# Softmax shift rows built on chip from masks instead of by DMA, with all engine issue orders rewritten

A Trainium2 kernel in raw Bass, reviewed for correctness before it was run.

## The reference

~~~python
import numpy as np
import jax
import jax.numpy as jnp
def _softmax(x, axis=-1):
    return jax.nn.softmax(x, axis=axis)
def _gelu(x):
    return jax.nn.gelu(x, approximate=True)
def _silu(x):
    return jax.nn.silu(x)
def _sigmoid(x):
    return jax.nn.sigmoid(x)
def _layernorm(x, axis=-1, eps=1e-05):
    m = jnp.mean(x, axis=axis, keepdims=True)
    v = jnp.var(x, axis=axis, keepdims=True)
    return (x - m) / jnp.sqrt(v + eps)
def _scatter_add(tgt, idx, src, axis=0):
    return tgt.at[idx].add(src)
def _segment_sum(src, seg, n):
    return jax.ops.segment_sum(src, seg, n)
kernel_name = 'mk_xattn_seq_d1_seqx_r2_8ccbed'
def setup_inputs(seed: int=0):
    np.random.seed(seed)
    _w = jnp.asarray
    def _rec_inputs():
        import jax
        import jax.numpy as jnp
        _rk = jax.random.key(seed)
        x = -0.0002928 + 1 * jax.random.normal(jax.random.fold_in(_rk, 1), (32, 512, 512), jnp.float32)
        _lenS = 512 - jax.random.randint(jax.random.fold_in(_rk, 7), (32,), 0, max(1, 512 // 4) + 1, jnp.int32)
        _lenS2 = 512 - jax.random.randint(jax.random.fold_in(_rk, 8), (32,), 0, max(1, 512 // 4) + 1, jnp.int32)
        _ctx_1024P = jax.random.normal(jax.random.fold_in(_rk, 11), (32, 16, 512), jnp.float32)
        _ctx_1024c = jax.random.dirichlet(jax.random.fold_in(_rk, 511), 0.3 * jnp.ones((16,), jnp.float32), (32, 512))
        _ctx_1024t = jnp.einsum('bsk,bkd->bsd', _ctx_1024c, _ctx_1024P)
        _ctx_1024t = _ctx_1024t * jax.lax.rsqrt(jnp.mean(jnp.square(_ctx_1024t)) + 1e-12) * 0.953939
        ctx_1024 = 2.81802e-05 + 1.00001 * (_ctx_1024t + 0.3 * jax.random.normal(jax.random.fold_in(_rk, 611), (32, 512, 512), jnp.float32))
        return (x, ctx_1024)
    x, ctx_1024 = _rec_inputs()
    def _L0_xattn_setup():
        import jax, jax.numpy as jnp
        import numpy as np
        D_Q = 512
        D_KV = 512
        D_ATTN = 512
        NUM_HEADS = 16
        D_HEAD = D_ATTN // NUM_HEADS
        def layer_norm(x, gamma, beta, eps=1e-05):
            mu = jnp.mean(x, axis=-1, keepdims=True)
            var = jnp.var(x, axis=-1, keepdims=True)
            return (x - mu) * jax.lax.rsqrt(var + eps) * gamma + beta
        key = jax.random.key(seed)
        ks = jax.random.split(key, 10)
        B, N_q, N_kv = (4, 512, 2048)
        s_q = 1.0 / np.sqrt(D_Q)
        s_kv = 1.0 / np.sqrt(D_KV)
        s_a = 1.0 / np.sqrt(D_ATTN)
        return {'q': jax.random.normal(ks[0], (B, N_q, D_Q), jnp.float32), 'kv': jax.random.normal(ks[1], (B, N_kv, D_KV), jnp.float32), 'q_norm_g': jnp.ones((D_Q,), jnp.float32), 'q_norm_b': jnp.zeros((D_Q,), jnp.float32), 'kv_norm_g': jnp.ones((D_KV,), jnp.float32), 'kv_norm_b': jnp.zeros((D_KV,), jnp.float32), 'Wq': jax.random.normal(ks[2], (D_Q, D_ATTN), jnp.float32) * s_q, 'Wk': jax.random.normal(ks[3], (D_KV, D_ATTN), jnp.float32) * s_kv, 'Wv': jax.random.normal(ks[4], (D_KV, D_ATTN), jnp.float32) * s_kv, 'Wo': jax.random.normal(ks[5], (D_ATTN, D_Q), jnp.float32) * s_a, 'bo': jnp.zeros((D_Q,), jnp.float32)}
    _L0_xattn_all = _L0_xattn_setup()
    _L0_xattn_in = {k: v for k, v in _L0_xattn_all.items() if k in ('q_norm_g', 'q_norm_b', 'kv_norm_g', 'kv_norm_b', 'Wq', 'Wk', 'Wv', 'Wo', 'bo')}
    del _L0_xattn_all
    return {'x': x, 'ctx_1024': ctx_1024, 'L0_xattn_q_norm_g': _L0_xattn_in['q_norm_g'], 'L0_xattn_q_norm_b': _L0_xattn_in['q_norm_b'], 'L0_xattn_kv_norm_g': _L0_xattn_in['kv_norm_g'], 'L0_xattn_kv_norm_b': _L0_xattn_in['kv_norm_b'], 'L0_xattn_Wq': _L0_xattn_in['Wq'], 'L0_xattn_Wk': _L0_xattn_in['Wk'], 'L0_xattn_Wv': _L0_xattn_in['Wv'], 'L0_xattn_Wo': _L0_xattn_in['Wo'], 'L0_xattn_bo': _L0_xattn_in['bo']}
def reference(x, ctx_1024, L0_xattn_q_norm_g, L0_xattn_q_norm_b, L0_xattn_kv_norm_g, L0_xattn_kv_norm_b, L0_xattn_Wq, L0_xattn_Wk, L0_xattn_Wv, L0_xattn_Wo, L0_xattn_bo):
    import jax
    import jax.numpy as jnp
    def _L0_xattn_ref(q, kv, q_norm_g, q_norm_b, kv_norm_g, kv_norm_b, Wq, Wk, Wv, Wo, bo):
        import jax, jax.numpy as jnp
        import numpy as np
        D_Q = 512
        D_KV = 512
        D_ATTN = 512
        NUM_HEADS = 16
        D_HEAD = D_ATTN // NUM_HEADS
        def layer_norm(x, gamma, beta, eps=1e-05):
            mu = jnp.mean(x, axis=-1, keepdims=True)
            var = jnp.var(x, axis=-1, keepdims=True)
            return (x - mu) * jax.lax.rsqrt(var + eps) * gamma + beta
        B, N_q, _ = q.shape
        N_kv = kv.shape[1]
        qn = layer_norm(q, q_norm_g, q_norm_b)
        kvn = layer_norm(kv, kv_norm_g, kv_norm_b)
        Q = (qn @ Wq).reshape(B, N_q, NUM_HEADS, D_HEAD).transpose(0, 2, 1, 3)
        K = (kvn @ Wk).reshape(B, N_kv, NUM_HEADS, D_HEAD).transpose(0, 2, 1, 3)
        V = (kvn @ Wv).reshape(B, N_kv, NUM_HEADS, D_HEAD).transpose(0, 2, 1, 3)
        scores = jnp.einsum('bhqd,bhkd->bhqk', Q, K) / jnp.sqrt(jnp.float32(D_HEAD))
        attn = jax.nn.softmax(scores, axis=-1)
        ctx = jnp.einsum('bhqk,bhkd->bhqd', attn, V)
        ctx = ctx.transpose(0, 2, 1, 3).reshape(B, N_q, D_ATTN)
        out = q + jax.nn.gelu(ctx @ Wo + bo, approximate=False)
        return out
    x = _L0_xattn_ref(x, ctx_1024, L0_xattn_q_norm_g, L0_xattn_q_norm_b, L0_xattn_kv_norm_g, L0_xattn_kv_norm_b, L0_xattn_Wq, L0_xattn_Wk, L0_xattn_Wv, L0_xattn_Wo, L0_xattn_bo)
    return x
_drawn_inputs = setup_inputs
def setup_inputs(seed=0):
    import zlib
    import numpy as np
    out = dict(_drawn_inputs(seed))
    spreads = {'L0_xattn_q_norm_g': (1.0, 0.6),
     'L0_xattn_q_norm_b': (0.0, 0.76),
     'L0_xattn_kv_norm_g': (1.0, 0.2),
     'L0_xattn_kv_norm_b': (0.0, 0.1),
     'L0_xattn_bo': (0.0, 0.1)}
    factors = {}
    for name, (base, spread) in spreads.items():
        noise = np.random.default_rng([zlib.crc32(name.encode()), seed]).standard_normal(out[name].shape)
        drawn = base * np.exp(spread * noise) if base else spread * noise
        out[name] = jnp.asarray(drawn.astype(out[name].dtype))
    for name, factor in factors.items():
        out[name] = (out[name] * factor).astype(out[name].dtype)
    return out
~~~

## The kernel before

This version passed the check below.

~~~python
from contextlib import ExitStack
import concourse.bass as bass
from concourse import mybir
ALU = mybir.AluOpType
ACT = mybir.ActivationFunctionType
AX_X = mybir.AxisListType.X
F32 = mybir.dt.float32
F32R = mybir.dt.float32r
P = 128
D = 512
NC = D // P
HEADS = 16
DH = D // HEADS
NZ = D // DH
HU = P // DH
NU = HEADS // HU
KROWS = 3 * DH
SROW = KROWS
SCALE = float(DH) ** -0.5
EPS = 1e-5
PARTS = 3
OVER_BATCH = ("v", "o", "gelu", "res_add", "store", "res", "load", "ln", "la", "lv", "norm", "x", "first_res")
ORDER = {
    "pe": (
        "v*3 q k st q*2 st k st k st s*2 st z st s st v*3 pv st s*2 st o st*2 o*3 s st pv st o s*2 st*2 o s st s "
        "pv s*2 o s o s*2 o s pv m",
        "o*2 q*2 o q st*2 k*2 st k s st z st s x s st*2 x s st pv st s*2 st x*2 st pv s st s st x st s*2 st*2 pv "
        "s*2 x s x s*3 pv m",
        "x q*3 k st k st*2 k st*2 z st*2 pv s st s st s st s st s st s st s st s st s st pv s*2 pv s*5 pv m",
        "k*2 q k q st*2 q st*2 v st*2 pv st*2 s v s st s st z s st*2 s v st s*2 st v st s*2 st pv s*2 v s v s*2 "
        "pv s*2 pv m",
    ),
    "act": (
        "v st*2 q st k st*2 split st*2 v st*3 norm st gelu st*3 norm gelu st*2 gelu m shift",
        "gelu norm st q st*2 k norm st*4 x*2 st*2 norm x st x st*4 x norm*2 st*2 x*2 norm m shift x split",
        "st q st*5 k st*10 m shift split",
        "k st*7 q st*5 v st*3 v split st m shift",
    ),
    "dve": (
        "q s k ln zt zr zb cn s la s ln*2 lv la s la s lv ln s la s*4 ln lv s la s*2 ln s*3 m",
        "lv la lv q ln*2 la s k lv la zt lv s*2 lv zr s x*2 zb s*2 x s*2 x s*2 x s*6 x*2 m cn",
        "x q zt zr zb s*7 k s*2 cn s*7 m",
        "k s q s*4 zt s zr s zb s*2 cn s*7 m",
    ),
    "pool": (
        "split ln res_add ln add*2 res_add add res_add ln add*3 ln",
        "ln*4 add*6 res_add split",
        "add*4 split add*2",
        "add*6 split",
    ),
    "sp": (
        "load*6 store load*2 res rq rk store",
        "res rq rk store",
        "rk rq store first_res",
        "rq rk first_res",
    ),
}
def items(engine):
    orders = [order.split() for order in ORDER[engine]]
    early = sum(int(t.partition("*")[2] or 1) for t in orders[NU - 1] if t.partition("*")[0] == "v")
    steps, of_batch = [], {"v": early}
    for s, order in enumerate(orders):
        of_step, step = {}, []
        if s == NU - 1:
            of_batch["v"] = 0
        for token in order:
            kind, _, times = token.partition("*")
            for _i in range(int(times or 1)):
                count = of_batch if kind in OVER_BATCH else of_step
                i = count.get(kind, 0)
                count[kind] = i + 1
                if kind in ("st", "s"):
                    step.append((kind, i // NC, i % NC))
                elif engine == "pe" and kind in ("q", "k", "v", "o"):
                    step.append((kind, i // PARTS, i % PARTS))
                else:
                    step.append((kind, i, 0))
        steps.append(step)
    return steps
PLAN = {engine: items(engine) for engine in ORDER}
for _n in range(2 * NC):
    for _s in range(NU):
        if ("x", _n, 0) in PLAN["pe"][_s]:
            assert _s > 1 or PLAN["pe"][_s].index(("x", _n, 0)) > PLAN["pe"][1].index(
                ("q" if _n < NC else "k", 0, PARTS - 1))
AFTER_ST = []
for _s in range(NU):
    _last = PLAN["pe"][_s].index(("st", NC - 1, HU - 1))
    AFTER_ST.append(next(_n for _kind, _n, _part in PLAN["pe"][_s][_last:] if _kind == "pv"))
GEN = []
GEN_AT = {}
for _s in range(NU):
    for _kind, _n, _part in PLAN["pe"][_s]:
        if _part == 0 and _kind in ("v", "o", "x"):
            GEN_AT[(_kind, _n)] = len(GEN)
            GEN.append((_kind, {"v": _s // (NU - 1), "o": -1, "x": 1}[_kind], _n, 2 * NC if _kind == "x" else NC))
        if _part == 0 and _kind in ("q", "k", "m", "z"):
            _off = _s + {"q": 2, "k": 2, "m": 1, "z": -1}[_kind]
            GEN_AT[(_kind, _off % NU)] = len(GEN)
            GEN.append((_kind, _off // NU, _off % NU, NU))
assert len(GEN) % 2 == 0
def build(nc, x, ctx_in, q_g, q_b, kv_g, kv_b, wq, wk, wv, wo, bo, out):
    B = x.shape[0]
    with ExitStack() as es:
        def sb(name, shape, dt=F32):
            return es.enter_context(nc.sbuf_tensor(name, shape, dt))
        def ps(name):
            return es.enter_context(nc.psum_tensor(name, [P, D], F32))
        def sem(name):
            return es.enter_context(nc.semaphore(name))
        w_hl = {n: sb(f"w_{n}", [P, 2, NC, D], F32R) for n in "qkvo"}
        q_stack = sb("q_stack", [P, 2, HU, D], F32R)
        k_stack = sb("k_stack", [P, 2, HU, D], F32R)
        q_nat = sb("q_nat", [P, 2, D], F32R)
        k_nat = sb("k_nat", [P, 2, D], F32R)
        xt = {"x": sb("xT", [P, 2, NC, D], F32R), "c": sb("cT", [P, 2, NC, D], F32R)}
        v_sb = sb("v_sb", [P, NC, D])
        probs = sb("probs", [P, NC, HU, D])
        ctx_hl = sb("ctx_hl", [P, 2, NU, D], F32R)
        ctx_n = sb("ctx_n", [P, D])
        tok = sb("tok", [P, 2 * NC, D])
        res = sb("res", [P, 2, D])
        act_out = sb("act_out", [P, D])
        rows = sb("rows", [P, 2 * P], F32R)
        bias_rows = sb("bias_rows", [P, D], F32R)
        bias_pick = sb("bias_pick", [P, P], F32R)
        z_inv = sb("z_inv", [P, NZ])
        ident = sb("ident", [P, P])
        ones = sb("ones", [P, DH])
        maxes = sb("maxes", [P, 2, HU * NC])
        stats = sb("stats", [P, 8, 6])
        moments = sb("moments", [P, 8, 2])
        neg_shift = sb("neg_shift", [P, 8])
        var_eps = sb("var_eps", [P, 8])
        neg_mean = sb("neg_mean", [P, 8])
        spare = sb("spare", [P, 8])
        rstd = sb("rstd", [P, 8])
        minus_half = sb("minus_half", [P, 1])
        bias_q = sb("bias_q", [P, NU])
        bias_k = sb("bias_k", [P, NU])
        bias_nat = sb("bias_nat", [P, 3, NU])
        norm_cols = sb("norm_cols", [P, 4, NC])
        score = [ps(f"score{i}") for i in range(NC)]
        ctx_ps = [ps(f"ctx{i}") for i in range(2)]
        gen = [ps(f"gen{i}") for i in range(2)]
        full = {k: sem(f"{k}_in_psum") for k in "vomzxqk"}
        free = {k: sem(f"{k}_out_of_psum") for k in "vomzxqk"}
        st_full = sem("st_full")
        s_full = sem("s_full")
        exp_done = sem("exp_done")
        max_done = sem("max_done")
        pv_done = sem("pv_done")
        q_hi = sem("q_hi")
        k_hi = sem("k_hi")
        x_hi = sem("x_hi")
        m_hi = sem("m_hi")
        stack_used = sem("stack_used")
        q_stacked = sem("q_stacked")
        k_stacked = sem("k_stacked")
        shift_rows = sem("shift_rows")
        pool_added = sem("pool_added")
        ctx_read = sem("ctx_read")
        ctx_hi = sem("ctx_hi")
        ctx_split = sem("ctx_split")
        res_loaded = [sem(f"res_loaded{i}") for i in range(2)]
        act_out_free = sem("act_out_free")
        stored = [sem(f"stored{i}") for i in range(2)]
        tile_loaded = [sem(f"tile_loaded{i}") for i in range(8)]
        ln_stats = sem("ln_stats")
        ln_aggr = sem("ln_aggr")
        ln_var = sem("ln_var")
        ln_rstd = sem("ln_rstd")
        ln_done = sem("ln_done")
        ln_shift = sem("ln_shift")
        z_inverted = sem("z_inverted")
        z_spread = sem("z_spread")
        consts = sem("consts")
        w_loaded = sem("w_loaded")
        cols_loaded = sem("cols_loaded")
        bias_mm = sem("bias_mm")
        bias_cols = sem("bias_cols")
        bias_placed = sem("bias_placed")
        bo_mm = sem("bo_mm")
        bo_row = sem("bo_row")
        bo_hi = sem("bo_hi")
        bo_lo = sem("bo_lo")
        bo_placed = sem("bo_placed")
        w_scaled = sem("w_scaled")
        w_hi = sem("w_hi")
        w_ready = sem("w_ready")
        x_v = x.rearrange("b (i p) d -> (b i) p d", p=P)
        c_v = ctx_in.rearrange("b (i p) d -> (b i) p d", p=P)
        out_v = out.rearrange("b (i p) d -> (b i) p d", p=P)
        def known(b):
            return isinstance(b, int)
        def raw(ap):
            return ap.bitcast(F32)
        def valid(b):
            return not known(b) or 0 <= b < B
        def wait(eng, s, value):
            assert known(value) or value.min_val > 0
            if not known(value) or value > 0:
                eng.wait_ge(s, value)
        def unit(b, s, off):
            return b + (s + off) // NU, (s + off) % NU
        def gen_at(kind, n):
            return gen[GEN_AT[(kind, n)] % 2]
        def gen_bank(eng, b, kind, n):
            back = GEN_AT[(kind, n)] - 2
            while back > -3 * len(GEN):
                kind2, off, n2, per = GEN[back % len(GEN)]
                b2 = b + off + back // len(GEN)
                if valid(b2):
                    wait(eng, free[kind2], b2 * per + n2 + 1)
                    break
                back -= 2
            return gen_at(kind, n)
        def by_head(name, ap):
            return ap.rearrange("p (u j d) -> p u j d", j=HU, d=DH) if name in "qk" else ap
        def by_dim(name, ap):
            return ap.rearrange("p (u d j) -> p u j d", j=HU, d=DH) if name in "qk" else ap
        def all_batches(eng, batch):
            batch(-1)
            batch(0)
            with eng.Fori(1, B - 1) as b:
                batch(b)
            batch(B - 1)
            batch(B)
        block = es.enter_context(nc.Block())
        @block.sync
        def _(sp):
            for n, w in enumerate((wo, wq, wk, wv)):
                sp.dma_start(probs[:, n], w.rearrange("(c p) n -> p c n", p=P)).then_inc(w_loaded, 16)
            sp.wait_ge(bias_cols, 3)
            for n, dst in enumerate((bias_q, bias_k)):
                for j in range(HU):
                    sp.dma_start(dst[j:P - HU + j + 1:HU, :],
                                 bias_nat[DH * j:DH * (j + 1), n, :]).then_inc(bias_placed, 16)
            sp.wait_ge(bo_lo, 1)
            sp.wait_ge(consts, 9)
            for part in range(2):
                sp.dma_start(raw(bias_rows[part:part + 1, :]), raw(k_nat[0:1, part, :])).then_inc(bo_placed, 16)
            def load_tile(b, i):
                if valid(b - 1):
                    wait(sp, full["x"], 8 * (b - 1) + i + 1)
                src = x_v[NC * b + i] if i < NC else c_v[NC * b + i - NC]
                sp.dma_start(tok[:, i, :], src).then_inc(tile_loaded[i], 16)
            def load_residual(b, i):
                sp.dma_start(res[:, i % 2, :], x_v[NC * b + i]).then_inc(res_loaded[i % 2], 16)
            def restack(u, nat, stack, parts, done):
                for third, part in enumerate(parts):
                    sp.dma_start(raw(stack[DH * third:DH * (third + 1), u % 2, :, :]),
                                 raw(nat[:, part, :])).then_inc(done, 16)
            def batch(b):
                for s in range(NU):
                    b1, u1 = unit(b, s, 1)
                    b2, u2 = unit(b, s, 2)
                    for kind, n, part in PLAN["sp"][s]:
                        if kind == "load" and valid(b + 1):
                            load_tile(b + 1, n)
                        if kind in ("rq", "rk") and valid(b2):
                            which = kind[1]
                            wait(sp, free[which], NU * b2 + u2 + 1)
                            wait(sp, stack_used, NU * b2 + u2 + 1)
                            if which == "q":
                                restack(u2, q_nat, q_stack, (0, 0, 1), q_stacked)
                            else:
                                restack(u2, k_nat, k_stack, (0, 1, 0), k_stacked)
                        if kind == "res" and valid(b - 1):
                            wait(sp, stored[n], 16 * (2 * (b - 1) + 1))
                            load_residual(b - 1, 2 + n)
                        if kind == "first_res" and valid(b):
                            wait(sp, stored[n], 16 * (2 * b))
                            load_residual(b, n)
                        if kind == "store" and valid(b - 1):
                            wait(sp, act_out_free, 4 * (b - 1) + n + 2)
                            sp.dma_start(out_v[NC * (b - 1) + n], res[:, n % 2, :]).then_inc(stored[n % 2], 16)
            all_batches(sp, batch)
            for i in range(2):
                sp.wait_ge(stored[i], 16 * 2 * B)
        @block.gpsimd
        def _(pool):
            pool.memset(ident[:], 0.0).then_inc(consts, 1)
            pool.memset(ones[:], 1.0).then_inc(consts, 1)
            pool.memset(minus_half[:], -0.5).then_inc(consts, 1)
            pool.memset(raw(bias_rows[:]), 0.0).then_inc(consts, 1)
            pool.memset(raw(bias_pick[:]), 0.0).then_inc(consts, 1)
            pool.memset(raw(rows[:]), 0.0).then_inc(consts, 1)
            pool.memset(act_out[:], 0.0).then_inc(act_out_free, 1)
            pool.wait_ge(consts, 6)
            pool.wait_ge(act_out_free, 1)
            pool.memset(raw(k_stack[SROW:SROW + 2, :, :, :]), 1.0).then_inc(consts, 1)
            pool.memset(raw(bias_pick[0:2, :]), 1.0).then_inc(consts, 1)
            pool.wait_ge(consts, 8)
            pool.affine_select(out=ident[:], in_=ident[:], compare_op=ALU.not_equal, fill=1.0, base=0,
                               pattern=[[-1, P]], channel_multiplier=1).then_inc(consts, 1)
            def add(t, n):
                c, half = n // 2, n % 2
                heads = slice(HU // 2 * half, HU // 2 * (half + 1))
                wait(pool, exp_done, 16 * t + HU * (c + 1) + 2 * (half + 1))
                wait(pool, pv_done, 4 * t + c + 2)
                if c > 0:
                    wait(pool, pool_added, 6 * t + n - 1)
                pool.tensor_tensor(probs[:, c + 1, heads], probs[:, c + 1, heads], probs[:, c, heads],
                                   ALU.add).then_inc(pool_added, 1)
            def batch(b):
                for s in range(NU):
                    bp, up = unit(b, s, -1)
                    for kind, n, part in PLAN["pool"][s]:
                        if kind == "add" and valid(b):
                            add(NU * b + s, n)
                        if kind == "ln" and valid(b + 1):
                            k = 8 * (b + 1) + n
                            wait(pool, ln_var, k + 1)
                            wait(pool, ln_done, k - 7)
                            pool.tensor_tensor(rstd[:, n:n + 1], var_eps[:, n:n + 1], minus_half[:],
                                               ALU.pow).then_inc(ln_rstd, 1)
                            wait(pool, ln_rstd, k + 1)
                            pool.tensor_tensor(neg_shift[:, n:n + 1], neg_mean[:, n:n + 1], rstd[:, n:n + 1],
                                               ALU.mult).then_inc(ln_shift, 1)
                        if kind == "res_add" and valid(b - 1):
                            wait(pool, free["o"], 4 * (b - 1) + n + 1)
                            wait(pool, res_loaded[n % 2], 16 * (2 * (b - 1) + n // 2 + 1))
                            pool.tensor_tensor(res[:, n % 2], res[:, n % 2], act_out[:], ALU.add).then_inc(act_out_free, 1)
                        if kind == "split" and valid(bp):
                            wait(pool, ctx_hi, NU * bp + up + 1)
                            pool.tensor_tensor(ctx_hl[:, 1, up], ctx_n[:], raw(ctx_hl[:, 0, up]),
                                               ALU.subtract).then_inc(ctx_split, 1)
            all_batches(pool, batch)
        @block.scalar
        def _(act):
            for n, col in enumerate((q_g, q_b, kv_g, kv_b)):
                act.dma_start(norm_cols[:, n, :], col.rearrange("(c p) -> p c", p=P),
                              allow_slow_non_contiguous=True).then_inc(cols_loaded, 16)
            act.dma_start(ctx_n[0:1, :], bo.rearrange("(a n) -> a n", a=1)).then_inc(cols_loaded, 16)
            act.wait_ge(w_loaded, 16 * 4)
            for n, name in enumerate("oqkv"):
                for c in range(NC):
                    if n > 0:
                        act.wait_ge(w_scaled, NC * (n - 1) + c + 1)
                    act.activation(by_dim(name, w_hl[name][:, 0, c, :]), by_head(name, probs[:, n, c, :]),
                                   ACT.Identity).then_inc(w_hi, 1)
            act.wait_ge(bo_row, 1)
            act.activation(k_nat[0:1, 0, :], ctx_n[0:1, :], ACT.Identity).then_inc(bo_hi, 1)
            act.wait_ge(bo_placed, 32)
            act.wait_ge(bias_placed, 16 * 2 * HU)
            def batch(b):
                for s in range(NU):
                    t = NU * b + s
                    b1, u1 = unit(b, s, 1)
                    b2, u2 = unit(b, s, 2)
                    bp, up = unit(b, s, -1)
                    for kind, n, part in PLAN["act"][s]:
                        if kind == "st" and valid(b):
                            if n < 3 and part % 2 == 0:
                                wait(act, pool_added, 6 * (t - 1) + 2 * n + part // 2 + 1)
                            if n == 3 and part == 0:
                                wait(act, full["z"], t)
                            i = HU * n + part
                            wait(act, st_full, 16 * t + i + 1)
                            act.activation(probs[:, n, part, :], score[i % 2][:], ACT.Exp,
                                           scale=SCALE).then_inc(exp_done, 1)
                        if kind == "split" and valid(bp):
                            wait(act, ctx_read, NU * bp + up + 1)
                            if up == 0:
                                wait(act, full["o"], NC * b)
                            act.activation(ctx_hl[:, 0, up, :], ctx_n[:], ACT.Identity).then_inc(ctx_hi, 1)
                        bv = b + (s == NU - 1)
                        if kind == "v" and valid(bv):
                            wait(act, full["v"], 4 * bv + n + 1)
                            wait(act, pv_done, 16 * (bv - 1) + 12 + n + 1)
                            act.activation(v_sb[:, n, :], gen_at("v", n)[:], ACT.Identity).then_inc(free["v"], 1)
                        if kind == "gelu" and valid(b - 1):
                            wait(act, full["o"], 4 * (b - 1) + n + 1)
                            wait(act, act_out_free, 4 * (b - 1) + n + 1)
                            act.activation(act_out[:], gen_at("o", n)[:], ACT.Gelu).then_inc(free["o"], 1)
                        if kind == "norm" and valid(b + 1):
                            tile = tok[:, n, :]
                            wait(act, ln_shift, 8 * (b + 1) + n + 1)
                            act.activation(tile, tile, ACT.Identity, bias=neg_shift[:, n:n + 1],
                                           scale=rstd[:, n:n + 1]).then_inc(ln_done, 1)
                        if kind == "x" and valid(b + 1):
                            wait(act, full["x"], 8 * (b + 1) + n + 1)
                            act.activation(xt["x" if n < NC else "c"][:, 0, :, P * (n % NC):P * (n % NC + 1)],
                                           gen_at("x", n)[:].rearrange("p (c n) -> p c n", c=NC),
                                           ACT.Identity).then_inc(x_hi, 1)
                        if kind == "q" and valid(b2):
                            wait(act, full["q"], NU * b2 + u2 + 1)
                            wait(act, q_stacked, 48 * (NU * b2 + u2))
                            act.activation(q_nat[:, 0, :], gen_at("q", u2)[:], ACT.Identity,
                                           bias=bias_q[:, u2:u2 + 1]).then_inc(q_hi, 1)
                        if kind == "k" and valid(b2):
                            wait(act, full["k"], NU * b2 + u2 + 1)
                            wait(act, k_stacked, 48 * (NU * b2 + u2))
                            act.activation(k_nat[:, 0, :], gen_at("k", u2)[:], ACT.Identity,
                                           bias=bias_k[:, u2:u2 + 1]).then_inc(k_hi, 1)
                        if kind == "m" and valid(b1):
                            wait(act, full["m"], NU * b1 + u1 + 1)
                            wait(act, shift_rows, 32 * (NU * b1 + u1))
                            act.activation(rows[0:HU * NC, 0:P], gen_at("m", u1)[0:HU * NC, 0:P],
                                           ACT.Identity).then_inc(m_hi, 1)
                        if kind == "shift" and valid(b1):
                            wait(act, free["m"], NU * b1 + u1 + 1)
                            for part2 in range(2):
                                act.dma_start(
                                    raw(q_stack[SROW + part2:SROW + part2 + 1, u1 % 2, :, :].rearrange(
                                        "o h (c n) -> o (h c) n", n=P)),
                                    raw(rows[0:HU * NC, P * part2:P * (part2 + 1)])).then_inc(shift_rows, 16)
            all_batches(act, batch)
        @block.vector
        def _(dve):
            dve.memset(z_inv[:], 1.0).then_inc(stack_used, 2)
            dve.wait_ge(cols_loaded, 16 * 5)
            dve.wait_ge(w_loaded, 16 * 4)
            def low_weights(n, name):
                for c in range(NC):
                    dve.wait_ge(w_hi, NC * n + c + 1)
                    dve.tensor_tensor(by_dim(name, w_hl[name][:, 1, c, :]), by_head(name, probs[:, n, c, :]),
                                      by_dim(name, raw(w_hl[name][:, 0, c, :])), ALU.subtract).then_inc(w_ready, 1)
            low_weights(0, "o")
            for n, (name, gain) in enumerate((("q", 0), ("k", 2), ("v", 2))):
                dve.wait_ge(bias_mm, n + 1)
                dve.tensor_copy(bias_nat[:, n, :], score[n][:, 0:NU]).then_inc(bias_cols, 1)
                for c in range(NC):
                    w = probs[:, n + 1, c, :]
                    dve.tensor_scalar(w, w, norm_cols[:, gain, c:c + 1], None, ALU.mult).then_inc(w_scaled, 1)
                low_weights(n + 1, name)
            dve.wait_ge(bo_mm, 1)
            dve.tensor_tensor(ctx_n[0:1, :], score[3][0:1, :], ctx_n[0:1, :], ALU.add).then_inc(bo_row, 1)
            dve.wait_ge(bo_hi, 1)
            dve.tensor_tensor(k_nat[0:1, 1, :], ctx_n[0:1, :], raw(k_nat[0:1, 0, :]), ALU.subtract).then_inc(bo_lo, 1)
            dve.wait_ge(bias_placed, 16 * 2 * HU)
            def low_part(dst, psum, hi, done, bias=None):
                if bias is None:
                    dve.tensor_tensor(dst, psum, raw(hi), ALU.subtract).then_inc(done, 1)
                else:
                    dve.scalar_tensor_tensor(out=dst, in0=psum, scalar=bias, in1=raw(hi), op0=ALU.add,
                                             op1=ALU.subtract).then_inc(done, 1)
            def batch(b):
                for s in range(NU):
                    b1, u1 = unit(b, s, 1)
                    b2, u2 = unit(b, s, 2)
                    bp, up = unit(b, s, -1)
                    t1, t2, tp = NU * b1 + u1, NU * b2 + u2, NU * bp + up
                    for kind, n, part in PLAN["dve"][s]:
                        if kind == "s" and valid(b1):
                            i = NC * n + part
                            if i == 0:
                                wait(dve, full["m"], t1 - 1)
                            wait(dve, s_full, 16 * t1 + i + 1)
                            dve.tensor_reduce(maxes[:, u1 % 2, i:i + 1], score[2 + i % 2][:], AX_X, ALU.max,
                                              negate=True).then_inc(max_done, 1)
                        if kind == "zt" and valid(bp):
                            wait(dve, full["z"], tp + 1)
                            wait(dve, ctx_split, tp)
                            dve.transpose(ctx_n[:], gen_at("z", up)[:]).then_inc(free["z"], 1)
                        if kind == "zr" and valid(bp):
                            wait(dve, free["z"], tp + 1)
                            dve.reciprocal(z_inv[:], ctx_n[:].rearrange("p (b c) -> p b c", c=DH)[:, :, 0]).then_inc(z_inverted, 1)
                        if kind == "zb" and valid(bp):
                            wait(dve, z_inverted, tp + 1)
                            dve.transpose(ctx_n[:].rearrange("p (b c) -> p b c", c=DH),
                                          z_inv[:].unsqueeze(2).to_broadcast([P, NZ, DH])).then_inc(z_spread, 1)
                        if kind == "cn" and valid(bp):
                            wait(dve, z_spread, tp + 1)
                            wait(dve, pv_done, 4 * tp + 4)
                            dve.tensor_tensor(ctx_n[:], ctx_ps[up % 2][:], ctx_n[:], ALU.mult).then_inc(ctx_read, 1)
                        if kind == "ln" and valid(b + 1):
                            wait(dve, tile_loaded[n], 16 * (b + 2))
                            dve.bn_stats(stats[:, n, :], tok[:, n, :]).then_inc(ln_stats, 1)
                        if kind == "la" and valid(b + 1):
                            k = 8 * (b + 1) + n
                            wait(dve, ln_stats, k + 1)
                            wait(dve, ln_shift, k - 7)
                            dve.memset(spare[:, n:n + 1], 0.0)
                            dve.bn_aggr(moments[:, n, :], stats[:, n, :]).then_inc(ln_aggr, 1)
                        if kind == "lv" and valid(b + 1):
                            k = 8 * (b + 1) + n
                            wait(dve, ln_aggr, k + 1)
                            wait(dve, ln_rstd, k - 7)
                            dve.tensor_scalar(var_eps[:, n:n + 1], moments[:, n, 1:2], EPS, None, ALU.add)
                            dve.tensor_scalar(neg_mean[:, n:n + 1], moments[:, n, 0:1], -1.0, None,
                                              ALU.mult).then_inc(ln_var, 1)
                        if kind == "x" and valid(b + 1):
                            src = xt["x" if n < NC else "c"]
                            cols = slice(P * (n % NC), P * (n % NC + 1))
                            wait(dve, x_hi, 8 * (b + 1) + n + 1)
                            low_part(src[:, 1, :, cols], gen_at("x", n)[:].rearrange("p (c n) -> p c n", c=NC),
                                     src[:, 0, :, cols], free["x"])
                        if kind == "q" and valid(b2):
                            wait(dve, q_hi, t2 + 1)
                            low_part(q_nat[:, 1, :], gen_at("q", u2)[:], q_nat[:, 0, :], free["q"],
                                     bias_q[:, u2:u2 + 1])
                        if kind == "k" and valid(b2):
                            wait(dve, k_hi, t2 + 1)
                            low_part(k_nat[:, 1, :], gen_at("k", u2)[:], k_nat[:, 0, :], free["k"],
                                     bias_k[:, u2:u2 + 1])
                        if kind == "m" and valid(b1):
                            wait(dve, m_hi, t1 + 1)
                            low_part(rows[0:HU * NC, P:2 * P], gen_at("m", u1)[0:HU * NC, 0:P],
                                     rows[0:HU * NC, 0:P], free["m"])
            all_batches(dve, batch)
        @block.tensor
        def _(pe):
            pe.wait_ge(consts, 9)
            pe.wait_ge(cols_loaded, 16 * 5)
            pe.wait_ge(w_loaded, 16 * 4)
            for n, shift in enumerate((1, 3, 3)):
                for u in range(NU):
                    for c in range(NC):
                        mm = pe.matmul(score[n][:, u:u + 1], probs[:, n + 1, c, P * u:P * (u + 1)],
                                       norm_cols[:, shift, c:c + 1], start=(c == 0), stop=(c == NC - 1))
                mm.then_inc(bias_mm, 1)
            pe.wait_ge(bias_cols, 3)
            for u in range(NU):
                mm = pe.matmul(score[3][0:1, :], bias_nat[:, 2, u:u + 1], probs[:, 0, u, :], start=(u == 0),
                               stop=(u == NU - 1))
            mm.then_inc(bo_mm, 1)
            pe.wait_ge(w_ready, 16)
            pe.wait_ge(bo_placed, 32)
            def product(bank, stationary, moving, part, closed=True):
                hs, hm = ((0, 0), (0, 1), (1, 0))[part]
                for c in range(NC):
                    mm = pe.matmul(bank[:, :], stationary(hs, c), moving(hm, c), start=(part == 0 and c == 0),
                                   stop=(closed and part == PARTS - 1 and c == NC - 1))
                return mm
            def batch(b):
                for s in range(NU):
                    b1, u1 = unit(b, s, 1)
                    b2, u2 = unit(b, s, 2)
                    bp, up = unit(b, s, -1)
                    t, t1, t2, tp = NU * b + s, NU * b1 + u1, NU * b2 + u2, NU * bp + up
                    for kind, n, part in PLAN["pe"][s]:
                        if kind == "st" and valid(b):
                            i = HU * n + part
                            if i == 0:
                                wait(pe, shift_rows, 32 * (t + 1))
                            wait(pe, exp_done, 16 * t + i - 1)
                            pe.matmul(score[i % 2][:, :], k_stack[0:SROW + 2, s % 2, part, P * n:P * (n + 1)],
                                      q_stack[0:SROW + 2, s % 2, part, :], start=True, stop=True).then_inc(st_full, 1)
                        if kind == "s" and valid(b1):
                            i = NC * n + part
                            if i == 0:
                                wait(pe, q_stacked, 48 * (t1 + 1))
                                wait(pe, k_stacked, 48 * (t1 + 1))
                            wait(pe, max_done, 16 * t1 + i - 1)
                            pe.matmul(score[2 + i % 2][:, :], q_stack[0:KROWS, u1 % 2, n, P * part:P * (part + 1)],
                                      k_stack[0:KROWS, u1 % 2, n, :], start=True, stop=True).then_inc(s_full, 1)
                        if kind == "pv" and valid(b):
                            wait(pe, exp_done, 16 * t + 4 * n + 4)
                            if n == 0:
                                wait(pe, ctx_read, t - 1)
                            if s == 0:
                                wait(pe, free["v"], 4 * b + n + 1)
                            for j in range(HU):
                                lo = P * s + DH * j
                                mm = pe.matmul(ctx_ps[s % 2][DH * j:DH * (j + 1), :], v_sb[:, n, lo:lo + DH],
                                               probs[:, n, j, :], start=(n == 0), stop=(n == NC - 1))
                                if n == AFTER_ST[s] and j == 0:
                                    mm.then_inc(stack_used, 1)
                            mm.then_inc(pv_done, 1)
                        if kind == "z" and valid(bp):
                            bank = gen_bank(pe, b, "z", up)
                            wait(pe, pool_added, 6 * tp + 6)
                            for j in range(HU):
                                mm = pe.matmul(bank[DH * j:DH * (j + 1), :], ones[:], probs[:, 3, j, :], start=True,
                                               stop=True)
                            mm.then_inc(full["z"], 1)
                        bv = b + (s == NU - 1)
                        if kind == "v" and valid(bv):
                            bank = gen_bank(pe, b, "v", n) if part == 0 else gen_at("v", n)
                            if s == NU - 1 and n == 0 and part == 0:
                                wait(pe, free["x"], 8 * (bv + 1))
                            mm = product(bank, lambda h, c: xt["c"][:, h, c, P * n:P * (n + 1)],
                                         lambda h, c: w_hl["v"][:, h, c, :], part)
                            if part == PARTS - 1:
                                mm.then_inc(full["v"], 1)
                        if kind == "o" and valid(b - 1):
                            if n == 0 and part == 0:
                                wait(pe, ctx_split, NU * b)
                            bank = gen_bank(pe, b, "o", n) if part == 0 else gen_at("o", n)
                            product(bank, lambda h, c: ctx_hl[:, h, c, P * n:P * (n + 1)],
                                    lambda h, c: w_hl["o"][:, h, c, :], part, closed=False)
                            if part == PARTS - 1:
                                pe.matmul(bank[:, :], bias_pick[:, :], bias_rows[:, :],
                                          start=False, stop=True).then_inc(full["o"], 1)
                        if kind == "x" and valid(b + 1):
                            bank = gen_bank(pe, b, "x", n)
                            wait(pe, ln_done, 8 * (b + 1) + n + 1)
                            for c in range(NC):
                                mm = pe.matmul(bank[:, P * c:P * (c + 1)],
                                               tok[:, n, P * c:P * (c + 1)], ident[:], start=True,
                                               stop=True, is_transpose=True)
                            mm.then_inc(full["x"], 1)
                        if kind in ("q", "k") and valid(b2):
                            bank = gen_bank(pe, b, kind, u2) if part == 0 else gen_at(kind, u2)
                            if part == 0 and u2 == 0:
                                wait(pe, free["x"], 8 * b2 + (NC if kind == "q" else 2 * NC))
                            src = xt["x" if kind == "q" else "c"]
                            mm = product(bank, lambda h, c: w_hl[kind][:, h, c, P * u2:P * (u2 + 1)],
                                         lambda h, c: src[:, h, c, :], part)
                            if part == PARTS - 1:
                                mm.then_inc(full[kind], 1)
                        if kind == "m" and valid(b1):
                            bank = gen_bank(pe, b, "m", u1)
                            wait(pe, max_done, 16 * (t1 + 1))
                            pe.matmul(bank[0:HU * NC, 0:P], maxes[:, u1 % 2, :], ident[:], start=True, stop=True,
                                      is_transpose=True).then_inc(full["m"], 1)
            all_batches(pe, batch)
_INS = ["x", "ctx_1024", "L0_xattn_q_norm_g", "L0_xattn_q_norm_b", "L0_xattn_kv_norm_g", "L0_xattn_kv_norm_b",
        "L0_xattn_Wq", "L0_xattn_Wk", "L0_xattn_Wv", "L0_xattn_Wo", "L0_xattn_bo"]
def kernel(**inputs):
    import numpy as np
    import concourse.bacc as bacc
    from concourse.bass_utils import run_bass_kernel_spmd
    nc = bacc.Bacc("TRN2", target_bir_lowering=False, num_devices=1, dynamic_dma_scratch_size=1024)
    arrays, args = {}, []
    for name in _INS:
        a = np.ascontiguousarray(inputs[name])
        arrays[f"in_{name}"] = a
        args.append(nc.dram_tensor(f"in_{name}", a.shape, mybir.dt.from_np(a.dtype), kind="ExternalInput").ap())
    shape = arrays["in_x"].shape
    args.append(nc.dram_tensor("out_0", shape, F32, kind="ExternalOutput").ap())
    build(nc, *args)
    r = run_bass_kernel_spmd(nc, [arrays], core_ids=[0])
    return r.results[0]["out_0"]
~~~

## The change

The negated row maxima used to reach `q_stack` as two DMA-written rows matched by rows of ones in `k_stack`. They are now split into high and low parts before the transpose, transposed twice over into PSUM rows 64–127, and multiplied by `chunk_mask` straight into `q_stack` rows 96–127. `k_stack` rows 96–127 hold a constant head mask, so a full 128-row score matmul picks out the right head and query chunk. ScalarE and VectorE share the copy, each reading its own quadrant of the bank, and the issue orders of all engines are retuned around the shorter path.

~~~diff
--- before.py
+++ after.py
@@ -15,45 +15,47 @@
 HU = P // DH
 NU = HEADS // HU
 KROWS = 3 * DH
 SROW = KROWS
+SHIFTS = P - SROW
 SCALE = float(DH) ** -0.5
 EPS = 1e-5
 PARTS = 3
+FREED = {"m": 4}
 OVER_BATCH = ("v", "o", "gelu", "res_add", "store", "res", "load", "ln", "la", "lv", "norm", "x", "first_res")
 ORDER = {
     "pe": (
-        "v*3 q k st q*2 st k st k st s*2 st z st s st v*3 pv st s*2 st o st*2 o*3 s st pv st o s*2 st*2 o s st s "
-        "pv s*2 o s o s*2 o s pv m",
-        "o*2 q*2 o q st*2 k*2 st k s st z st s x s st*2 x s st pv st s*2 st x*2 st pv s st s st x st s*2 st*2 pv "
-        "s*2 x s x s*3 pv m",
-        "x q*3 k st k st*2 k st*2 z st*2 pv s st s st s st s st s st s st s st s st s st pv s*2 pv s*5 pv m",
-        "k*2 q k q st*2 q st*2 v st*2 pv st*2 s v s st s st z s st*2 s v st s*2 st v st s*2 st pv s*2 v s v s*2 "
-        "pv s*2 pv m",
+        "v*2 q st q v st*2 q st k*2 s k s pv z s st v st*2 v st v s st*2 s o*3 s st pv s st o s st s st o s st s "
+        "st pv s o s o s o s*2 o pv m",
+        "o*2 st o q st q*2 st k*3 s z st*2 s x s st*2 x s st s pv s st*2 x s x s st s st pv st s st s x st s st "
+        "pv s*2 x*2 s*2 m pv x",
+        "q st*2 q st q st k st*2 k st z pv st*2 s*2 k s*2 st s st s st s st s st s st s st pv s*2 pv s*4 pv m",
+        "k*2 st*2 k st*2 q*2 st v st*2 pv st q st s st s st s v st s*2 z st s*2 st v s st s st pv s*2 v s*2 v s v "
+        "s*2 pv*2 m",
     ),
     "act": (
-        "v st*2 q st k st*2 split st*2 v st*3 norm st gelu st*3 norm gelu st*2 gelu m shift",
-        "gelu norm st q st*2 k norm st*4 x*2 st*2 norm x st x st*4 x norm*2 st*2 x*2 norm m shift x split",
-        "st q st*5 k st*10 m shift split",
-        "k st*7 q st*5 v st*3 v split st m shift",
+        "st v st*2 q st k st*3 split st*2 v st gelu norm st*5 gelu st gelu norm m*2 norm*2",
+        "gelu st*3 q k st*2 x st norm x st*2 norm st x st x st*2 norm st*2 x norm st x st x m*2 split",
+        "x st*4 q st*4 k st*8 split m*2",
+        "st*3 k st*7 q st*5 v*2 st m*2 split",
     ),
     "dve": (
-        "q s k ln zt zr zb cn s la s ln*2 lv la s la s lv ln s la s*4 ln lv s la s*2 ln s*3 m",
-        "lv la lv q ln*2 la s k lv la zt lv s*2 lv zr s x*2 zb s*2 x s*2 x s*2 x s*6 x*2 m cn",
-        "x q zt zr zb s*7 k s*2 cn s*7 m",
-        "k s q s*4 zt s zr s zb s*2 cn s*7 m",
+        "q ln s la ln k zt zr zb lv cn s*2 ln la*2 s ln s*2 lv s*4 lv s ln s la*2 s lv s lv s*2 mh ml m*2",
+        "ln*2 la*2 lv ln q s lv k zt la s*2 x s lv x s*3 x s*2 x s zr s zb s x s*4 x mh ml x m*2 cn",
+        "x q zt zr zb s*9 k s cn s*6 mh ml m*2",
+        "k s*3 q s*5 zt s zr s*5 zb s*2 mh ml cn m*2",
     ),
     "pool": (
-        "split ln res_add ln add*2 res_add add res_add ln add*3 ln",
-        "ln*4 add*6 res_add split",
-        "add*4 split add*2",
+        "split ln res_add ln add*2 ln*2 res_add add res_add add*3",
+        "ln*4 add*6 split res_add",
+        "add*6 split",
         "add*6 split",
     ),
     "sp": (
-        "load*6 store load*2 res rq rk store",
-        "res rq rk store",
-        "rk rq store first_res",
-        "rq rk first_res",
+        "load*8 store res rq store rk",
+        "res rq rk store first_res",
+        "rk rq",
+        "store first_res rq rk",
     ),
 }
 def items(engine):
     orders = [order.split() for order in ORDER[engine]]
@@ -120,15 +122,17 @@
         ctx_n = sb("ctx_n", [P, D])
         tok = sb("tok", [P, 2 * NC, D])
         res = sb("res", [P, 2, D])
         act_out = sb("act_out", [P, D])
-        rows = sb("rows", [P, 2 * P], F32R)
         bias_rows = sb("bias_rows", [P, D], F32R)
         bias_pick = sb("bias_pick", [P, P], F32R)
         z_inv = sb("z_inv", [P, NZ])
         ident = sb("ident", [P, P])
         ones = sb("ones", [P, DH])
         maxes = sb("maxes", [P, 2, HU * NC])
+        max_hl = sb("max_hl", [P, P], F32R)
+        chunk_mask = sb("chunk_mask", [P, NC])
+        head_mask = sb("head_mask", [P, HU])
         stats = sb("stats", [P, 8, 6])
         moments = sb("moments", [P, 8, 2])
         neg_shift = sb("neg_shift", [P, 8])
         var_eps = sb("var_eps", [P, 8])
@@ -152,13 +156,14 @@
         pv_done = sem("pv_done")
         q_hi = sem("q_hi")
         k_hi = sem("k_hi")
         x_hi = sem("x_hi")
-        m_hi = sem("m_hi")
+        max_hi = sem("max_hi")
+        max_lo = sem("max_lo")
+        mask_made = sem("mask_made")
         stack_used = sem("stack_used")
         q_stacked = sem("q_stacked")
         k_stacked = sem("k_stacked")
-        shift_rows = sem("shift_rows")
         pool_added = sem("pool_added")
         ctx_read = sem("ctx_read")
         ctx_hi = sem("ctx_hi")
         ctx_split = sem("ctx_split")
@@ -210,9 +215,9 @@
             while back > -3 * len(GEN):
                 kind2, off, n2, per = GEN[back % len(GEN)]
                 b2 = b + off + back // len(GEN)
                 if valid(b2):
-                    wait(eng, free[kind2], b2 * per + n2 + 1)
+                    wait(eng, free[kind2], FREED.get(kind2, 1) * (b2 * per + n2 + 1))
                     break
                 back -= 2
             return gen_at(kind, n)
         def by_head(name, ap):
@@ -236,9 +241,9 @@
                 for j in range(HU):
                     sp.dma_start(dst[j:P - HU + j + 1:HU, :],
                                  bias_nat[DH * j:DH * (j + 1), n, :]).then_inc(bias_placed, 16)
             sp.wait_ge(bo_lo, 1)
-            sp.wait_ge(consts, 9)
+            sp.wait_ge(consts, 11)
             for part in range(2):
                 sp.dma_start(raw(bias_rows[part:part + 1, :]), raw(k_nat[0:1, part, :])).then_inc(bo_placed, 16)
             def load_tile(b, i):
                 if valid(b - 1):
@@ -284,17 +289,24 @@
             pool.memset(ones[:], 1.0).then_inc(consts, 1)
             pool.memset(minus_half[:], -0.5).then_inc(consts, 1)
             pool.memset(raw(bias_rows[:]), 0.0).then_inc(consts, 1)
             pool.memset(raw(bias_pick[:]), 0.0).then_inc(consts, 1)
-            pool.memset(raw(rows[:]), 0.0).then_inc(consts, 1)
+            pool.memset(raw(max_hl[:]), 0.0).then_inc(consts, 1)
             pool.memset(act_out[:], 0.0).then_inc(act_out_free, 1)
             pool.wait_ge(consts, 6)
             pool.wait_ge(act_out_free, 1)
-            pool.memset(raw(k_stack[SROW:SROW + 2, :, :, :]), 1.0).then_inc(consts, 1)
+            pool.memset(head_mask[:], 1.0).then_inc(consts, 1)
             pool.memset(raw(bias_pick[0:2, :]), 1.0).then_inc(consts, 1)
             pool.wait_ge(consts, 8)
             pool.affine_select(out=ident[:], in_=ident[:], compare_op=ALU.not_equal, fill=1.0, base=0,
                                pattern=[[-1, P]], channel_multiplier=1).then_inc(consts, 1)
+            pool.wait_ge(consts, 9)
+            picks = head_mask[SROW:P, :]
+            pool.affine_select(out=picks, in_=picks, compare_op=ALU.is_ge, fill=0.0, base=0,
+                               pattern=[[-2 * NC, HU]], channel_multiplier=1).then_inc(consts, 1)
+            pool.wait_ge(consts, 10)
+            pool.affine_select(out=picks, in_=picks, compare_op=ALU.is_ge, fill=0.0, base=2 * NC - 1,
+                               pattern=[[2 * NC, HU]], channel_multiplier=-1).then_inc(consts, 1)
             def add(t, n):
                 c, half = n // 2, n % 2
                 heads = slice(HU // 2 * half, HU // 2 * (half + 1))
                 wait(pool, exp_done, 16 * t + HU * (c + 1) + 2 * (half + 1))
@@ -343,8 +355,9 @@
             act.wait_ge(bo_row, 1)
             act.activation(k_nat[0:1, 0, :], ctx_n[0:1, :], ACT.Identity).then_inc(bo_hi, 1)
             act.wait_ge(bo_placed, 32)
             act.wait_ge(bias_placed, 16 * 2 * HU)
+            act.wait_ge(mask_made, 1)
             def batch(b):
                 for s in range(NU):
                     t = NU * b + s
                     b1, u1 = unit(b, s, 1)
@@ -395,22 +408,23 @@
                             act.activation(k_nat[:, 0, :], gen_at("k", u2)[:], ACT.Identity,
                                            bias=bias_k[:, u2:u2 + 1]).then_inc(k_hi, 1)
                         if kind == "m" and valid(b1):
                             wait(act, full["m"], NU * b1 + u1 + 1)
-                            wait(act, shift_rows, 32 * (NU * b1 + u1))
-                            act.activation(rows[0:HU * NC, 0:P], gen_at("m", u1)[0:HU * NC, 0:P],
-                                           ACT.Identity).then_inc(m_hi, 1)
-                        if kind == "shift" and valid(b1):
-                            wait(act, free["m"], NU * b1 + u1 + 1)
-                            for part2 in range(2):
-                                act.dma_start(
-                                    raw(q_stack[SROW + part2:SROW + part2 + 1, u1 % 2, :, :].rearrange(
-                                        "o h (c n) -> o (h c) n", n=P)),
-                                    raw(rows[0:HU * NC, P * part2:P * (part2 + 1)])).then_inc(shift_rows, 16)
+                            c = NC // 2 + n
+                            act.activation(q_stack[SROW:P, u1 % 2, :, P * c:P * (c + 1)],
+                                           gen_at("m", u1)[SROW - SHIFTS:SROW, 0:P].unsqueeze(1).to_broadcast([SHIFTS, HU, P]),
+                                           ACT.Identity, scale=chunk_mask[SROW - SHIFTS:SROW, c:c + 1]).then_inc(free["m"], 1)
             all_batches(act, batch)
         @block.vector
         def _(dve):
             dve.memset(z_inv[:], 1.0).then_inc(stack_used, 2)
+            dve.wait_ge(consts, 11)
+            dve.tensor_reduce(chunk_mask[:], ident[:].rearrange("p (g c) -> p c g", c=NC), AX_X,
+                              ALU.add).then_inc(mask_made, 1)
+            for slot in range(2):
+                dve.tensor_copy(k_stack[SROW:P, slot, :, :],
+                                head_mask[SROW:P, :].unsqueeze(2).to_broadcast([SHIFTS, HU, D])).then_inc(mask_made, 1)
+            dve.wait_ge(mask_made, 3)
             dve.wait_ge(cols_loaded, 16 * 5)
             dve.wait_ge(w_loaded, 16 * 4)
             def low_weights(n, name):
                 for c in range(NC):
@@ -435,8 +449,13 @@
                     dve.tensor_tensor(dst, psum, raw(hi), ALU.subtract).then_inc(done, 1)
                 else:
                     dve.scalar_tensor_tensor(out=dst, in0=psum, scalar=bias, in1=raw(hi), op0=ALU.add,
                                              op1=ALU.subtract).then_inc(done, 1)
+            def max_part(part):
+                return max_hl[:, SROW - SHIFTS:P].rearrange("p (k h l c) -> p k h l c", k=2, l=2, c=NC)[:, :, :, part, :]
+            def max_pair(u):
+                both = maxes[:, u % 2, :].unsqueeze(1).to_broadcast([P, 2, HU * NC])
+                return both.rearrange("p k (h c) -> p k h c", c=NC)
             def batch(b):
                 for s in range(NU):
                     b1, u1 = unit(b, s, 1)
                     b2, u2 = unit(b, s, 2)
@@ -494,16 +513,25 @@
                         if kind == "k" and valid(b2):
                             wait(dve, k_hi, t2 + 1)
                             low_part(k_nat[:, 1, :], gen_at("k", u2)[:], k_nat[:, 0, :], free["k"],
                                      bias_k[:, u2:u2 + 1])
+                        if kind == "mh" and valid(b1):
+                            wait(dve, max_done, 16 * (t1 + 1))
+                            wait(dve, full["m"], t1)
+                            dve.tensor_copy(max_part(0), max_pair(u1)).then_inc(max_hi, 1)
+                        if kind == "ml" and valid(b1):
+                            wait(dve, max_hi, t1 + 1)
+                            dve.tensor_tensor(max_part(1), max_pair(u1), raw(max_part(0)),
+                                              ALU.subtract).then_inc(max_lo, 1)
                         if kind == "m" and valid(b1):
-                            wait(dve, m_hi, t1 + 1)
-                            low_part(rows[0:HU * NC, P:2 * P], gen_at("m", u1)[0:HU * NC, 0:P],
-                                     rows[0:HU * NC, 0:P], free["m"])
+                            wait(dve, full["m"], t1 + 1)
+                            dve.tensor_scalar(q_stack[SROW:P, u1 % 2, :, P * n:P * (n + 1)],
+                                              gen_at("m", u1)[SROW:P, 0:P].unsqueeze(1).to_broadcast([SHIFTS, HU, P]),
+                                              chunk_mask[SROW:P, n:n + 1], None, ALU.mult).then_inc(free["m"], 1)
             all_batches(dve, batch)
         @block.tensor
         def _(pe):
-            pe.wait_ge(consts, 9)
+            pe.wait_ge(consts, 11)
             pe.wait_ge(cols_loaded, 16 * 5)
             pe.wait_ge(w_loaded, 16 * 4)
             for n, shift in enumerate((1, 3, 3)):
                 for u in range(NU):
@@ -533,12 +561,12 @@
                     for kind, n, part in PLAN["pe"][s]:
                         if kind == "st" and valid(b):
                             i = HU * n + part
                             if i == 0:
-                                wait(pe, shift_rows, 32 * (t + 1))
+                                wait(pe, free["m"], FREED["m"] * (t + 1))
                             wait(pe, exp_done, 16 * t + i - 1)
-                            pe.matmul(score[i % 2][:, :], k_stack[0:SROW + 2, s % 2, part, P * n:P * (n + 1)],
-                                      q_stack[0:SROW + 2, s % 2, part, :], start=True, stop=True).then_inc(st_full, 1)
+                            pe.matmul(score[i % 2][:, :], k_stack[:, s % 2, part, P * n:P * (n + 1)],
+                                      q_stack[:, s % 2, part, :], start=True, stop=True).then_inc(st_full, 1)
                         if kind == "s" and valid(b1):
                             i = NC * n + part
                             if i == 0:
                                 wait(pe, q_stacked, 48 * (t1 + 1))
@@ -602,10 +630,10 @@
                             if part == PARTS - 1:
                                 mm.then_inc(full[kind], 1)
                         if kind == "m" and valid(b1):
                             bank = gen_bank(pe, b, "m", u1)
-                            wait(pe, max_done, 16 * (t1 + 1))
-                            pe.matmul(bank[0:HU * NC, 0:P], maxes[:, u1 % 2, :], ident[:], start=True, stop=True,
+                            wait(pe, max_lo, t1 + 1)
+                            pe.matmul(bank[:, 0:P], raw(max_hl[:]), ident[:], start=True, stop=True,
                                       is_transpose=True).then_inc(full["m"], 1)
             all_batches(pe, batch)
 _INS = ["x", "ctx_1024", "L0_xattn_q_norm_g", "L0_xattn_q_norm_b", "L0_xattn_kv_norm_g", "L0_xattn_kv_norm_b",
         "L0_xattn_Wq", "L0_xattn_Wk", "L0_xattn_Wv", "L0_xattn_Wo", "L0_xattn_bo"]
~~~

## The check

The check is the build for the chip, then a run in the instruction-level simulator with its race detector on. The run must end, and the outputs must be finite and agree with the reference within bounds. The ways it can end:

A. it passes
B. a data race: two accesses to the same memory (SBUF, PSUM or DRAM) that nothing orders, a PSUM bank conflict among them
C. a semaphore race: a wait that different increments can meet, or an increment or clear that is not ordered with a wait and can change what the wait sees
D. deadlock or hang: instructions wait on each other for ever, whether the build finds the cycle, the simulator stops, or the run times out
E. NaN or inf turns up in an output or on the way
F. wrong values: finite, but they differ from the reference by more than the check allows
G. a read of memory that was never written or still holds another tile's data, or an access out of bounds
H. the build refuses the kernel: no space, an operand or instruction that the hardware rules do not allow, or a check of the builder such as low-precision accumulation
I. the chip stops the program with an error

## The review, before the run

Mask algebra. `max_part` puts head h, part l, chunk c of copy k in column 64+32k+8h+4l+c. After the transpose, rows 64–95 and 96–127 carry the same 32 values. `chunk_mask` reduces `ident` to p%4==c, right for both copies. `head_mask` keeps 8j ≤ r ≤ 8j+7. The product therefore leaves hi+lo of one head and one chunk. Any mask error would still be constant over the keys, so softmax would cancel it unless exp left its range.

Initialisation. `consts` counts 6 memsets, then 7 and 8, then three selects, giving 11. SP, DVE and PE wait for 11. The `k_stack` mask copies precede DVE's `w_ready` increments, and PE waits for 16 of those. ACT waits `mask_made` 1, which is the in-order `tensor_reduce`. Rows 96–127 of `q_stack` are fully covered: four chunks, all heads. Columns 0–63 of `max_hl` are zeroed.

`max_hl`. `mh` waits `full["m"]` at t1, so the previous transpose has finished reading. `ml` waits `max_hi`, and PE waits `max_lo`. `maxes` is now read only by DVE. Its reuse wait, `full["m"]` at t1-1, still implies that the older `ml` ended.

`free["m"]`. Two engines add two each, and the waits use `FREED["m"] * (t + 1)`. The danger is an increment for unit t+1 standing in for one of unit t. PE issues the transpose of t+1 after `st` of t, whose first matmul waits for all 4(t+1). Neither engine can increment for t+1 without that transpose's `full["m"]`. `gen_bank` scales by the same factor, and every wait on this semaphore is PE's.

`q_stack` reuse. The writers of unit t+1 wait for its transpose, which PE issues after every `st` of unit t-1, the last reader of that slot. The restack DMAs touch rows 0–95 only.

Orders. Each step keeps 16 `st`, 16 `s`, 4 `pv` and 3 parts each of `q` and `k`. Across a batch there are 12 `v`, 12 `o`, 8 `x`, 8 `ln`/`la`/`lv`/`norm`, 4 stores and 6 pool adds per step. `GEN` has 32 entries, which is even, and each item's last part precedes the first part of the next item in its bank.

Tight cycles, step 0. ACT `gelu` 1 sits before the 16th exp, while PE reaches the end of `o` 1 after `pv` 2, which needs only 12 exps. `st` 15 needs 14 exps, and 15 are done. SP's `rk` behind the second store needs `gelu` 1 and `res_add` 1, neither of which needs that restack.

Tight cycles, steps 1 and 3. In step 1, `m` takes x5's bank; DVE does x5 before `mh`, and ACT does x5 after exp 15. `x7` takes x6's bank; DVE does x6 before `m*2`, and ACT does x6 after exp 16, so nothing closes. In step 3, ACT `v` 1 needs `pv` 1, which needs 8 exps. The ends b=-1 and b=B skip invalid items consistently.

Residual traffic. `first_res` 0 follows the third store, and `first_res` 1 follows the fourth. Both wait for `stored` at 32b, and `res` 0 and 1 wait for the first store on their semaphore before the second is issued, so no two stores share one semaphore in flight.

Operands. The three-free-dimension patterns match those already used by `low_weights`. Partition starts are 64 and 96 with 32 rows. The transpose is fp32 throughout. SBUF use shrinks because `rows` is gone.

Least trust: ACT reads `gen_at("m", u1)[SROW - SHIFTS:SROW, 0:P]` while DVE reads `[SROW:P, 0:P]` of the same bank with nothing ordering the two. The Trainium skill's page "PSUM — Partial Sum Buffer" says collisions are per bank and 32-partition quadrant. These are quadrants 2 and 3, so the pair is allowed, but a checker that works on whole banks would object. ACT also reads quadrant 2 and writes SBUF partitions from 96, with the scale operand on the input's partitions; nothing in the earlier version exercised that shift.

Chances: A 84%, B 5%, C 2%, D 3%, E 1%, F 1%, G 1%, H 3%, I 0%.

Forecast: A

## The result

The version passed the check. It also gave the right result on a Trainium2 chip.

## Why

The evidence is one pass of the check and a right result on the chip. No run with a wait or mask removed is shown, so the broken variants below are not run.

**Four increments from two engines.** Each unit's transpose is drained by two ScalarE reads and two VectorE reads, each with `.then_inc(free["m"], 1)`. No engine's share is fixed within the count, so a waiter is safe only at a full multiple of four. Both kinds of waiter, all on TensorE, use one: `wait(pe, free["m"], FREED["m"] * (t + 1))` before the first `st`, and `FREED.get(kind2, 1) * (b2 * per + n2 + 1)` in `gen_bank`. Increments of the next unit cannot fill in, because its transpose is issued after those `st` matmuls and both readers wait for `full["m"]`.

The scaling in `gen_bank` carries real weight. On the TensorE list, step 1 ends `m pv x` and step 2 begins `q`, so `GEN` runs m, x, q, and `q` takes m's bank. That `q` stands ahead of the step's first `st`, so only `gen_bank` orders it after the four reads. In batch 0 this m belongs to unit 2 and the wait is 4·3 = 12. An unscaled wait would be 3, already met by unit 0's four increments, and `q` could then overwrite the bank under its readers.

**`max_hl`.** One buffer serves every unit. `mh` waits `full["m"]` at t1, so the previous transpose has read it. `ml` waits `max_hi` at t1 + 1, and the new transpose waits `max_lo` at t1 + 1. VectorE's own `m` reads of the previous unit stand earlier on its list and wait for the same count, so the first wait repeats an order that is already there.

**`q_stack` rows 96–127.** Unit t+1 uses the slot last read by the `st` matmuls of unit t−1. In every step's list `m` follows all sixteen `st`, so `full["m"]` at t1 + 1 implies that those reads are over. The restack DMAs write rows 0–95 only.

**One bank, two readers.** ScalarE reads `[SROW - SHIFTS:SROW, 0:P]`, partitions 64–95, and VectorE reads `[SROW:P, 0:P]`, partitions 96–127. The second copy of the rows (`k=2` in `max_part`) exists so that each has its own quadrant. The Trainium skill, under "PSUM — Partial Sum Buffer", puts collisions at bank × quadrant and reports different quadrants as clean. Had both read rows 96–127, nothing would have ordered them.

**The masks.** Row 64+32k+8h+4l+c holds head h, part l, chunk c. `chunk_mask` is 1 where p mod 4 equals c, and `head_mask` keeps rows 8j to 8j+7 of the upper 32. Rows 96–127 therefore add to each score the high plus low of one head and one chunk. `k_stack` is written before VectorE's `w_ready` increments, which TensorE awaits.

**Engine orders.** On the ScalarE step-0 list, `gelu` 1 comes after 15 exps. On the TensorE list the end of `o` 1 comes after all sixteen `st`; the last of these needs 14 exps. In step 3, ScalarE's `v*2` also follows 15 exps, and the second `pv` stands behind `st` 15, which again needs 14.

**Not settled.** A wrong shift is the same for every key, so softmax cancels it unless the exponential leaves its range. The right output therefore does not by itself prove the masks; the index algebra does. Nothing printed shows whether the two bank reads ever overlapped in time, or how the speed changed.

## On a chip

A simulator pass leaves open whether silicon accepts ScalarE and VectorE reading one PSUM bank together and ScalarE moving data from partitions 64–95 to 96–127. For the first, the PSUM page of the Trainium skill reports measured clean runs on different quadrants of a bank. The version also gave the right result on a Trainium2 chip, though nothing shown says that the two reads overlapped there.

## The review in hindsight

The forecast was right. The deciding step was the count on the shared semaphore: "Neither engine can increment for t+1 without that transpose's `full["m"]`", together with "`gen_bank` scales by the same factor". The place trusted least, two engines in one bank, was settled by quadrant, and the pass agrees.

One step is thinner than it should be. For step 3 the review says "ACT `v` 1 needs `pv` 1, which needs 8 exps". In the TensorE order that `pv` stands behind the sixteenth `st`, whose wait `16 * t + i - 1` asks for 14 exps. ScalarE has done 15 by then, so the conclusion holds, but with a margin of one, not seven. The review made the full argument for step 0 and not here.

The review also did not show why the factor in `gen_bank` matters: `q` of step 2 reaches m's bank before that step's first `st` wait.

## What to carry to other kernels

When a buffer drained by one engine comes to be drained by several that count on one semaphore, check that every wait on that semaphore asks for the full multiple, including waits built by a helper, and that no drain of the next fill can count towards it. Look for the waiter that reaches the buffer before any other wait covers it. When two engines read one PSUM bank without order, check that their partitions fall in different 32-partition quadrants. When issue orders are rewritten, count what stands ahead of the awaited instruction on its own engine, not only that instruction's own wait.
